# A change to a kernel

A Trainium2 kernel in Tile. Each change is traced through the code before it is run; then its result is given, and at the end why.

## The inputs

The reference program's inputs, by name, type and shape:

~~~text
x: float32 [4, 512, 512]
ctx_2048: float32 [4, 1024, 512]
mask_BxS2_bf1: bool [4, 1024]
L0_attn_wq_comp: float32 [512, 128]
L0_attn_wq_up: float32 [128, 2048]
L0_attn_wk: float32 [512, 128]
L0_attn_wv: float32 [512, 128]
L0_attn_q_norm_w: float32 [128]
L0_attn_k_norm_w: float32 [128]
L0_attn_sink_logit: float32 [16]
L0_attn_out_w1: float32 [4, 512, 512]
L0_attn_out_w2: float32 [2048, 512]
L0_xattn_Wq: float32 [512, 512]
L0_xattn_Wk: float32 [512, 128]
L0_xattn_Wv: float32 [512, 128]
L0_xattn_Wo: float32 [512, 512]
L0_ffn_w_gate: float32 [2048, 512]
L0_ffn_w_up: float32 [2048, 512]
L0_ffn_w_down: float32 [512, 2048]
~~~

## The kernel

This version passes the check below. Lines that stand in the diff are not repeated here, as marked.

~~~python
import math
from contextlib import ExitStack
import numpy as np
import concourse.bass as bass
import concourse.tile as tile
from concourse import mybir
from concourse.bass import ts
# ... lines 8 to 13 stand in the diff
AF = mybir.ActivationFunctionType
ALU = mybir.AluOpType
AX = mybir.AxisListType
PSUM = bass.MemoryType.PSUM
P = 128
B, T, D = 4, 512, 512
NT = B * T // P
QT = T // P
DC = D // P
G = 4
HG = 4
HEADS = G * HG
KEYS = 1024
KT = KEYS // P
DH = 32
FF = 2048
FC = FF // P
LN_EPS = 1e-5
RMS_EPS = 1e-6
Q_EPS = 1e-5
NEG = -1e30
# ... lines 35 to 49 stand in the diff
    const = ctx.enter_context(tc.tile_pool(name="const", bufs=1))
    resid = ctx.enter_context(tc.tile_pool(name="resid", bufs=1))
    small = ctx.enter_context(tc.tile_pool(name="small", bufs=4))
    xres = resid.tile([P, NT, D], F32, name="xres")
    for b in range(B):
        nc.sync.dma_start(
            out=xres[:, b * QT:(b + 1) * QT, :], in_=x[b].rearrange("(t p) d -> p t d", p=P)
        )
    ident = const.tile([P, P], F32, name="ident")
    make_identity(nc, ident)
    neghalf = const.tile([P, QT], F32, name="neghalf")
    nc.gpsimd.memset(neghalf, -0.5)
    def power_neg_half(dst, src):
        nc.gpsimd.tensor_tensor(dst, src, neghalf[:, :src.shape[1]], ALU.pow)
    def layernorm_stats(t0, n):
        stats = small.tile([P, QT, 6], F32, name="stats")
        mv = small.tile([P, QT, 2], F32, name="mv")
        veps = small.tile([P, QT], F32, name="veps")
        rstd = small.tile([P, QT], F32, name="rstd")
        for i in range(n):
            nc.vector.bn_stats(stats[:, i, :], xres[:, t0 + i, :])
            nc.vector.bn_aggr(mv[:, i, :], stats[:, i, :])
        nc.vector.tensor_scalar(veps[:, :n], mv[:, :n, 1], LN_EPS, None, ALU.add)
        power_neg_half(rstd[:, :n], veps[:, :n])
        return mv, rstd
    def normalize(dst, t, i, mv, rstd):
        nc.vector.tensor_scalar(
            dst, xres[:, t, :], mv[:, i, 0:1], rstd[:, i:i + 1], ALU.subtract, ALU.mult
        )
    def transpose_rows(pool, src, dst, tag="tr", copy=None):
        ps = pool.tile([P, DC, P], F32, tag=tag, name="tr_ps")
        for c in range(DC):
            nc.tensor.transpose(ps[:, c, :], src[:, ts(c, P)], ident)
        (copy or nc.scalar.copy)(dst, ps)
    with tc.tile_pool(name="aw", bufs=1) as aw, tc.tile_pool(name="akv", bufs=1) as akv:
        wqc_sb = aw.tile([P, DC, P], F32, name="wqc_sb")
        nc.sync.dma_start(out=wqc_sb, in_=wq_comp.rearrange("(c p) n -> p c n", p=P))
        wkv_sb = aw.tile([P, DC, 2 * P], F32, name="wkv_sb")
        nc.sync.dma_start(out=wkv_sb[:, :, 0:P], in_=wk.rearrange("(c p) n -> p c n", p=P))
        nc.sync.dma_start(out=wkv_sb[:, :, P:2 * P], in_=wv.rearrange("(c p) n -> p c n", p=P))
        cos_sb = aw.tile([P, QT, 64], F32, name="cos_sb")
        nc.sync.dma_start(out=cos_sb, in_=c_cos.rearrange("(t p) n -> p t n", p=P))
        sin_sb = aw.tile([P, QT, 64], F32, name="sin_sb")
        nc.sync.dma_start(out=sin_sb, in_=c_sin.rearrange("(t p) n -> p t n", p=P))
        wqu_sb = aw.tile([P, HEADS * P], F32, name="wqu_sb")
        nc.sync.dma_start(out=wqu_sb, in_=wq_up)
        kw_col = aw.tile([P, 1], F32, name="kw_col")
        nc.sync.dma_start(out=kw_col, in_=k_norm_w.rearrange("(p o) -> p o", o=1))
        qw_col = aw.tile([P, 1], F32, name="qw_col")
        nc.sync.dma_start(out=qw_col, in_=q_norm_w.rearrange("(p o) -> p o", o=1))
        nc.vector.tensor_scalar(qw_col, qw_col, 1.0 / math.sqrt(P), None, ALU.mult)
        sink_sb = aw.tile([P, HEADS], F32, name="sink_sb")
        nc.sync.dma_start(out=sink_sb, in_=sink.partition_broadcast(P))
        nsink_sb = aw.tile([P, HEADS], F32, name="nsink_sb")
        nc.vector.tensor_scalar(nsink_sb, sink_sb, -1.0, None, ALU.mult)
        older = aw.tile([P, P], F32, name="older")
        nc.gpsimd.memset(older, 0.0)
        nc.gpsimd.affine_select(
            out=older, in_=older, compare_op=ALU.is_ge, fill=1.0, base=0,
            pattern=[[-1, P]], channel_multiplier=1,
        )
        older_t = aw.tile([P, P], F32, name="older_t")
        nc.gpsimd.memset(older_t, 1.0)
        nc.gpsimd.affine_select(
            out=older_t, in_=older_t, compare_op=ALU.is_gt, fill=0.0, base=0,
            pattern=[[-1, P]], channel_multiplier=1,
        )
        newer_t = aw.tile([P, P], F32, name="newer_t")
        nc.gpsimd.memset(newer_t, 0.0)
        nc.gpsimd.affine_select(
            out=newer_t, in_=newer_t, compare_op=ALU.is_gt, fill=1.0, base=0,
            pattern=[[-1, P]], channel_multiplier=1,
        )
        neg_sb = aw.tile([P, P], F32, name="neg_sb")
        nc.gpsimd.memset(neg_sb, NEG)
        def heads(ap):
            return ap.unsqueeze(1).to_broadcast([P, HG, P])
        qcT = akv.tile([P, B * T], F32, name="qcT")
        kT = akv.tile([P, B * T], F32, name="kT")
        v_sb = akv.tile([P, NT, P], F32, name="v_sb")
        def rope_norm(work, dst, src, n, qt):
            sq = work.tile([P, n, P], F32, tag=f"sq{n}", name="sq")
            nc.scalar.activation(sq, src, AF.Square)
            ss = small.tile([P, HG], F32, tag="ss", name="ss")
            nc.vector.tensor_reduce(ss[:, :n], sq, AX.X, ALU.add)
            nc.vector.tensor_scalar(ss[:, :n], ss[:, :n], 1.0 / P, RMS_EPS, ALU.mult, ALU.add)
            rs = small.tile([P, HG], F32, tag="rs", name="rs")
            power_neg_half(rs[:, :n], ss[:, :n])
            def cols(t, lo, hi):
                return t[:, qt, lo:hi].unsqueeze(1).to_broadcast([P, n, hi - lo])
            ra = work.tile([P, n, 64], F32, tag=f"ra{n}", name="ra")
            rb = work.tile([P, n, 64], F32, tag=f"rb{n}", name="rb")
            nc.vector.tensor_tensor(ra, src[:, :, 0:64], cols(cos_sb, 0, 64), ALU.mult)
            nc.vector.tensor_tensor(rb[:, :, 0:32], src[:, :, 32:64], cols(sin_sb, 0, 32), ALU.mult)
            nc.vector.tensor_tensor(rb[:, :, 32:64], src[:, :, 0:32], cols(sin_sb, 32, 64), ALU.mult)
            nc.vector.tensor_tensor(ra, ra, rb, ALU.add)
            by = rs[:, :n].unsqueeze(2).to_broadcast([P, n, 64])
            nc.vector.tensor_tensor(dst[:, :, 0:64], ra, by, ALU.mult)
            nc.vector.tensor_tensor(dst[:, :, 64:P], src[:, :, 64:P], by, ALU.mult)
        with tc.tile_pool(name="a1", bufs=2) as a1, \
                tc.tile_pool(name="a1p", bufs=2, space=PSUM) as a1p:
            for b in range(B):
                hT = a1.tile([P, DC, T], F32, name="hT")
                mv, rstd = layernorm_stats(b * QT, QT)
                for i in range(QT):
                    h = a1.tile([P, D], F32, name="h")
                    normalize(h, b * QT + i, i, mv, rstd)
                    transpose_rows(a1p, h, hT[:, :, ts(i, P)])
                qc_ps = a1p.tile([P, T], F32, name="qc_ps")
                for c in range(DC):
                    nc.tensor.matmul(
                        qc_ps, lhsT=wqc_sb[:, c, :], rhs=hT[:, c, :], start=(c == 0), stop=(c == DC - 1)
                    )
                nc.scalar.copy(qcT[:, ts(b, T)], qc_ps)
                kn = a1.tile([P, QT, P], F32, name="kn")
                for i in range(QT):
                    kv_ps = a1p.tile([P, 2, P], F32, name="kv_ps")
                    for c in range(DC):
                        nc.tensor.matmul(
                            kv_ps, lhsT=hT[:, c, ts(i, P)], rhs=wkv_sb[:, c, :],
                            start=(c == 0), stop=(c == DC - 1),
                        )
                    nc.scalar.copy(v_sb[:, b * QT + i, :], kv_ps[:, 1, :])
                    rope_norm(a1, kn[:, i:i + 1, :], kv_ps[:, 0:1, :], 1, i)
                ktr = a1p.tile([P, QT, P], F32, tag="tr_ps", name="ktr")
                for i in range(QT):
                    nc.tensor.transpose(ktr[:, i, :], kn[:, i, :], ident)
                nc.vector.tensor_scalar(
                    kT[:, ts(b, T)], ktr.rearrange("p t k -> p (t k)"), kw_col, None, ALU.mult
                )
        with tc.tile_pool(name="a2w", bufs=2) as a2w, \
                tc.tile_pool(name="a2", bufs=2) as a2, \
                tc.tile_pool(name="a2mm", bufs=2, space=PSUM) as mm, \
                tc.tile_pool(name="a2tr", bufs=1, space=PSUM) as trp, \
                tc.tile_pool(name="a2sc", bufs=2, space=PSUM) as scp:
            def scores(g, b, qt):
                q_ps = mm.tile([P, HG, P], F32, tag="mm", name="q_ps")
                nc.tensor.matmul(
                    q_ps, lhsT=qcT[:, ts(b * QT + qt, P)], rhs=wqu_sb[:, ts(g, HG * P)],
                    start=True, stop=True,
                )
                qn = a2.tile([P, HG, P], F32, name="qn")
                rope_norm(a2, qn, q_ps, HG, qt)
                tr = trp.tile([P, HG, P], F32, tag="qtr", name="qtr")
                for h in range(HG):
                    nc.tensor.transpose(tr[:, h, :], qn[:, h, :], ident)
                qT = a2.tile([P, HG, P], F32, name="qT")
                nc.vector.tensor_scalar(qT, tr, qw_col, None, ALU.mult)
                sc = scp.tile([P, HG, 2 * P], F32, name="sc")
                first = 1 if qt == 0 else 0
                at = (b * QT + qt - 1 + first) * P
                for h in range(HG):
                    nc.tensor.matmul(
                        sc[:, h, first * P:], lhsT=qT[:, h, :], rhs=kT[:, at:(b * QT + qt + 1) * P],
                        start=True, stop=True,
                    )
                return sc
            def attend(g, b, qt, sc, attnT):
                s = a2.tile([P, HG, P], F32, name="s")
                nc.scalar.copy(s, sc[:, :, P:2 * P])
                nc.vector.copy_predicated(
                    s, heads(older.bitcast(U32)), heads(neg_sb) if qt == 0 else sc[:, :, 0:P]
                )
                nm = small.tile([P, HG], F32, tag="nm", name="nm")
                nc.vector.tensor_reduce(nm, s, AX.X, ALU.max, negate=True)
                nc.vector.tensor_tensor(nm, nm, nsink_sb[:, ts(g, HG)], ALU.min)
                p = a2.tile([P, HG, P], F32, name="p")
                den = small.tile([P, HG], F32, tag="den", name="den")
                for h in range(HG):
                    nc.scalar.activation(
                        p[:, h, :], s[:, h, :], AF.Exp, bias=nm[:, h:h + 1], accum_out=den[:, h:h + 1]
                    )
                es = small.tile([P, HG], F32, tag="es", name="es")
                nc.vector.tensor_tensor(es, nm, sink_sb[:, ts(g, HG)], ALU.add)
                nc.scalar.activation(es, es, AF.Exp)
                nc.vector.tensor_tensor(den, den, es, ALU.add)
                nc.vector.reciprocal(den, den)
                nc.vector.tensor_tensor(p, p, den.unsqueeze(2).to_broadcast([P, HG, P]), ALU.mult)
                ptr = trp.tile([P, HG, P], F32, tag="ptr", name="ptr")
                for h in range(HG):
                    nc.tensor.transpose(ptr[:, h, :], p[:, h, :], ident)
                pT = a2.tile([P, 2, HG, P], F32, name="pT")
                nc.vector.tensor_tensor(pT[:, 1], ptr, heads(newer_t), ALU.mult)
                if qt > 0:
                    nc.vector.tensor_tensor(pT[:, 0], ptr, heads(older_t), ALU.mult)
                av = mm.tile([P, HG, P], F32, tag="mm", name="av")
                t = b * QT + qt
                nc.tensor.matmul(av, lhsT=v_sb[:, t, :], rhs=pT[:, 1], start=True, stop=(qt == 0))
                if qt > 0:
                    nc.tensor.matmul(av, lhsT=v_sb[:, t - 1, :], rhs=pT[:, 0], start=False, stop=True)
                nc.scalar.copy(attnT[:, :, ts(qt, P)], av)
            def project(b, attnT, w1, w2):
                y1T = a2.tile([P, DC, T], F32, name="y1T", bufs=1)
                for oc in range(DC):
                    y1 = mm.tile([P, T], F32, tag="mm", name="y1")
                    for h in range(HG):
                        nc.tensor.matmul(
                            y1, lhsT=w1[:, h, ts(oc, P)], rhs=attnT[:, h, :],
                            start=(h == 0), stop=(h == HG - 1),
                        )
                    nc.scalar.copy(y1T[:, oc, :], y1)
                for qt in range(QT):
                    y2 = mm.tile([P, D], F32, tag="mm", name="y2")
                    for oc in range(DC):
                        nc.tensor.matmul(
                            y2, lhsT=y1T[:, oc, ts(qt, P)], rhs=w2[:, oc, :],
                            start=(oc == 0), stop=(oc == DC - 1),
                        )
                    t = b * QT + qt
                    nc.vector.tensor_tensor(xres[:, t, :], y2, xres[:, t, :], ALU.add)
            waiting = None
            units = [(g, b, qt) for g in range(G) for b in range(B) for qt in range(QT)]
            sc = scores(*units[0])
            for n, (g, b, qt) in enumerate(units):
                if b == 0 and qt == 0:
                    w1 = a2w.tile([P, HG, D], F32, name="w1")
                    nc.sync.dma_start(out=w1, in_=out_w1[g].rearrange("(c p) o -> p c o", p=P))
                    w2 = a2w.tile([P, DC, D], F32, name="w2")
                    nc.sync.dma_start(
                        out=w2, in_=out_w2[g * D:(g + 1) * D].rearrange("(c p) o -> p c o", p=P)
                    )
                if qt == 0:
                    attnT = a2.tile([P, HG, T], F32, name="attnT")
                after = scores(*units[n + 1]) if n + 1 < len(units) else None
                attend(g, b, qt, sc, attnT)
                sc = after
                if qt == 0 and waiting is not None:
                    project(*waiting)
                if qt == QT - 1:
                    waiting = (b, attnT, w1, w2)
            project(*waiting)
# ... lines 281 to 447 stand in the diff
    had = cw.tile([P, P], F32, name="had")
    nc.sync.dma_start(out=had, in_=c_had)
    ones = cw.tile([P, P], F32, name="ones")
    nc.gpsimd.memset(ones, 1.0)
    wgT = cw.tile([P, DC, FF], BF16, name="wgT")
    wuT = cw.tile([P, DC, FF], BF16, name="wuT")
    wdT = cw.tile([P, FC, D], BF16, name="wdT")
    steps = cw.tile([P, 3], F32, name="steps")
    with tc.tile_pool(name="c1", bufs=2) as c1, tc.tile_pool(name="c1p", bufs=2, space=PSUM) as c1p:
        for n, (w, dst) in enumerate(((w_gate, wgT), (w_up, wuT), (w_down, wdT))):
            nr, ncol = w.shape[0] // P, w.shape[1]
            raw = c1.tile([P, nr, ncol], F32, tag="raw", name="wraw")
            part = small.tile([P, 4], F32, tag="part", name="part")
            cut = nr // 4
            for k in range(4):
                nc.sync.dma_start(
                    out=raw[:, k * cut:(k + 1) * cut, :],
                    in_=w[k * cut * P:(k + 1) * cut * P].rearrange("(c p) n -> p c n", p=P),
                )
                nc.vector.tensor_reduce(
                    part[:, k:k + 1], raw[:, k * cut:(k + 1) * cut, :], AX.XY, ALU.add,
                    apply_absolute_value=True,
                )
            tot_ps = c1p.tile([P, 4], F32, name="tot_ps")
            nc.tensor.matmul(tot_ps, lhsT=ones, rhs=part, start=True, stop=True)
            mean = small.tile([P, 1], F32, tag="mean", name="mean")
            nc.vector.tensor_reduce(mean, tot_ps, AX.X, ALU.add)
            nc.vector.tensor_scalar(mean, mean, 1.0 / (FF * D), Q_EPS, ALU.mult, ALU.max)
            nc.vector.tensor_scalar(steps[:, n:n + 1], mean, 1.0 / 128.0, None, ALU.mult)
            inv = small.tile([P, 1], F32, tag="inv", name="inv")
            nc.vector.reciprocal(inv, mean)
            tern = c1.tile([P, nr, ncol], BF16, tag="tern", name="tern")
            for k in range(4):
                r = raw[:, k * cut:(k + 1) * cut, :]
                nc.vector.tensor_scalar(r, r, inv, -1.0, ALU.mult, ALU.max)
                nc.vector.tensor_scalar(r, r, 1.0, MAGIC, ALU.min, ALU.add)
                nc.vector.tensor_scalar(
                    tern[:, k * cut:(k + 1) * cut, :], r, MAGIC, None, ALU.subtract
                )
            step = min(8, nr)
            for c in range(ncol // P):
                for r0 in range(0, nr, step):
                    ps = c1p.tile([P, step, P], BF16, name="wtr")
                    for r in range(step):
                        nc.tensor.transpose(ps[:, r, :], tern[:, r0 + r, ts(c, P)], ident_b)
                    nc.scalar.copy(
                        dst[:, c, r0 * P:(r0 + step) * P], ps.rearrange("p r q -> p (r q)")
                    )
    with tc.tile_pool(name="c2", bufs=2) as c2, \
            tc.tile_pool(name="cgu", bufs=4, space=PSUM) as gup, \
            tc.tile_pool(name="ctr", bufs=2, space=PSUM) as ctr, \
            tc.tile_pool(name="cmm", bufs=2, space=PSUM) as cmm:
        def quantize(dst, src, tmp, amax, factor):
            inv = small.tile([P, 1], F32, tag="qinv", name="qinv")
            nc.vector.reciprocal(inv, amax)
            nc.vector.tensor_scalar(inv, inv, 128.0 * factor, None, ALU.mult)
            nc.vector.tensor_scalar(tmp, src, inv, MAGIC, ALU.mult, ALU.add)
            nc.vector.tensor_scalar(dst, tmp, MAGIC, 127.0, ALU.subtract, ALU.min)
        def rows_in(t, mv, rstd, i):
            h = c2.tile([P, D], F32, name="h3")
            normalize(h, t, i, mv, rstd)
            amax = small.tile([P, 1], F32, tag="amax", name="amax")
            nc.vector.tensor_reduce(amax, h, AX.X, ALU.max, apply_absolute_value=True)
            nc.vector.tensor_scalar(amax, amax, Q_EPS, None, ALU.max)
            xq = c2.tile([P, D], BF16, name="xq")
            quantize(xq, h, h, amax, 1.0)
            sgu = small.tile([P, 2], F32, tag="sgu", name="sgu")
            nc.vector.tensor_scalar(sgu, steps[:, 0:2], amax, None, ALU.mult)
            ps = ctr.tile([P, DC, P], BF16, tag="tr", name="xq_ps")
            for c in range(DC):
                nc.tensor.transpose(ps[:, c, :], xq[:, ts(c, P)], ident_b)
            xqT = c2.tile([P, DC, P], BF16, name="xqT")
            nc.vector.tensor_copy(xqT, ps)
            return xqT, sgu
        def gated(xqT, sgu):
            mid = c2.tile([P, FF], F32, name="mid")
            for n in range(FF // 512):
                g_ps = gup.tile([P, 512], F32, tag="gu", name="g_ps")
                u_ps = gup.tile([P, 512], F32, tag="gu", name="u_ps")
                for acc, w in ((g_ps, wgT), (u_ps, wuT)):
                    for c in range(DC):
                        nc.tensor.matmul(
                            acc, lhsT=xqT[:, c, :], rhs=w[:, c, ts(n, 512)],
                            start=(c == 0), stop=(c == DC - 1),
                        )
                sl = c2.tile([P, 512], F32, name="sl")
                nc.scalar.activation(sl, g_ps, AF.Silu, scale=sgu[:, 0:1])
                nc.vector.scalar_tensor_tensor(
                    mid[:, ts(n, 512)], u_ps, sgu[:, 1:2], sl, ALU.mult, ALU.mult
                )
            return mid
        def transform(mid):
            ya = c2.tile([P, FC, P], F32, name="ya")
            yb = c2.tile([P, FC, P], F32, name="yb")
            for q in range(FC // 4):
                mT = c2.tile([P, 4, P], F32, name="mT")
                transpose_rows(ctr, mid[:, ts(q, 512)], mT)
                y_ps = cmm.tile([P, 4, P], F32, tag="mm", name="y_ps")
                for k in range(4):
                    nc.tensor.matmul(y_ps[:, k, :], lhsT=mT[:, k, :], rhs=had, start=True, stop=True)
                nc.scalar.copy(ya[:, 4 * q:4 * q + 4, :], y_ps)
            src, dst = ya, yb
            for s in (1, 2, 4, 8):
                a, o = (
                    z.rearrange("p (n two s) i -> p n two (s i)", two=2, s=s) for z in (src, dst)
                )
                nc.vector.tensor_tensor(o[:, :, 0, :], a[:, :, 0, :], a[:, :, 1, :], ALU.add)
                nc.vector.tensor_tensor(o[:, :, 1, :], a[:, :, 0, :], a[:, :, 1, :], ALU.subtract)
                src, dst = dst, src
            y, tmp = (z.rearrange("p f i -> p (f i)") for z in (src, dst))
            amax = small.tile([P, 1], F32, tag="amax2", name="amax2")
            nc.vector.tensor_reduce(amax, y, AX.X, ALU.max, apply_absolute_value=True)
            nc.vector.tensor_scalar(amax, amax, HAD_SCALE, Q_EPS, ALU.mult, ALU.max)
            yq = c2.tile([P, FF], BF16, name="yq")
            quantize(yq, y, tmp, amax, HAD_SCALE)
            sd = small.tile([P, 1], F32, tag="sd", name="sd")
            nc.vector.tensor_tensor(sd, steps[:, 2:3], amax, ALU.mult)
            return yq, sd
        def down(t, yq, sd):
            yqT = c2.tile([P, FC, P], BF16, name="yqT")
            for q in range(2):
                ps = ctr.tile([P, 8, P], BF16, tag="tr", name="yq_ps")
                for k in range(8):
                    nc.tensor.transpose(ps[:, k, :], yq[:, ts(8 * q + k, P)], ident_b)
                nc.scalar.copy(yqT[:, 8 * q:8 * q + 8, :], ps)
            d_ps = cmm.tile([P, D], F32, tag="mm", name="d_ps")
            for f in range(FC):
                nc.tensor.matmul(
                    d_ps, lhsT=yqT[:, f, :], rhs=wdT[:, f, :], start=(f == 0), stop=(f == FC - 1)
                )
            res = c2.tile([P, D], F32, name="res")
            nc.vector.scalar_tensor_tensor(res, d_ps, sd, xres[:, t, :], ALU.mult, ALU.add)
            b, i = divmod(t, QT)
            nc.sync.dma_start(out=out[b, i * P:(i + 1) * P, :], in_=res)
        rows_q, mids, trans = {}, {}, {}
        for n in range(NT + 3):
            if n < NT:
                if n % QT == 0:
                    mv, rstd = layernorm_stats(n, QT)
                rows_q[n] = rows_in(n, mv, rstd, n % QT)
            if 0 <= n - 1 < NT:
                mids[n - 1] = gated(*rows_q.pop(n - 1))
            if 0 <= n - 2 < NT:
                trans[n - 2] = transform(mids.pop(n - 2))
            if 0 <= n - 3 < NT:
                down(n - 3, *trans.pop(n - 3))
def _shape_constants():
    f = np.float32
    inv = (f(1.0) / f(10000.0) ** (np.arange(0, 64, 2, dtype=f) / f(64))).astype(f)
    ang = np.arange(T, dtype=f)[:, None] * inv[None, :]
    cos, sin = np.cos(ang).astype(f), np.sin(ang).astype(f)
    had = np.ones((1, 1), f)
# ... lines 600 to 613 stand in the diff
    "x", "ctx_2048", "mask_BxS2_bf1", "L0_attn_wq_comp", "L0_attn_wq_up", "L0_attn_wk", "L0_attn_wv",
    "L0_attn_q_norm_w", "L0_attn_k_norm_w", "L0_attn_sink_logit", "L0_attn_out_w1", "L0_attn_out_w2",
    "L0_xattn_Wq", "L0_xattn_Wk", "L0_xattn_Wv", "L0_xattn_Wo",
    "L0_ffn_w_gate", "L0_ffn_w_up", "L0_ffn_w_down",
]
def kernel(**inputs):
    import concourse.bacc as _bacc
    import concourse.tile as _tile
    from concourse.bass_utils import run_bass_kernel_spmd as _run
    nc = _bacc.Bacc("TRN2", target_bir_lowering=False, num_devices=1)
    arrays, args = {}, []
    given = {name: np.ascontiguousarray(inputs[name]) for name in _INS}
    given["mask_BxS2_bf1"] = given["mask_BxS2_bf1"].view(np.uint8)
    for name, a in {**given, **_shape_constants()}.items():
        a = np.ascontiguousarray(a)
        arrays[f"in_{name}"] = a
        args.append(
            nc.dram_tensor(f"in_{name}", a.shape, mybir.dt.from_np(a.dtype), kind="ExternalInput").ap()
        )
    args.append(nc.dram_tensor("out_0", (B, T, D), F32, kind="ExternalOutput").ap())
    with _tile.TileContext(nc) as tc:
        decoder_layer(tc, *args)
    r = _run(nc, [arrays], core_ids=[0])
    return r.results[0]["out_0"]
~~~

## The check

Each version is built for the chip and then run in the instruction-level simulator with its race detector on. The run must end, and the outputs must be finite and agree with the reference within bounds. A version can fail by a data race, a semaphore race, a deadlock, NaN or inf, wrong values, a read of memory that it has not written, or a refusal by the build. The simulator fills memory that was never written with NaN and refuses most reads of bytes that still belong to an earlier tile. Tile gives a tile its slot at its first write; tiles of one tag take their slots in the order in which the code first writes them, while other ready work may be reordered; a deadlock over slots is found when the kernel is built.

## Change 1, to the kernel above

~~~diff
--- before.py
+++ after.py
@@ -8,6 +8,7 @@
 from concourse.masks import make_identity
 from concourse._compat import with_exitstack
 F32 = mybir.dt.float32
+F32R = mybir.dt.float32r
 BF16 = mybir.dt.bfloat16
 U32 = mybir.dt.uint32
 U8 = mybir.dt.uint8
@@ -35,15 +36,14 @@
 FAR = -(2.0 ** 100)
 MAGIC = 12582912.0
 HAD_SCALE = float(np.float32(1.0 / np.sqrt(FF)))
-R_POS, R_MASK, R_OFF = DH, DH + 1, DH + 2
-BLOCKS = (0, 64)
+R_POS, R_OFF, R_TOP = 3 * DH, 3 * DH + 2, 3 * DH + 3
 @with_exitstack
 def decoder_layer(
     ctx: ExitStack,
     tc: tile.TileContext,
     x, context, mask, wq_comp, wq_up, wk, wv, q_norm_w, k_norm_w, sink, out_w1, out_w2,
     xWq, xWk, xWv, xWo, w_gate, w_up, w_down,
-    c_cos, c_sin, c_had, c_qrows, c_ones, c_pos,
+    c_cos, c_sin, c_had, c_qrows, c_pos,
     out,
 ):
     nc = tc.nc
@@ -281,167 +281,262 @@
     with tc.tile_pool(name="bw", bufs=1) as bw, \
             tc.tile_pool(name="b1", bufs=1) as b1, \
             tc.tile_pool(name="b2", bufs=2) as b2, \
-            tc.tile_pool(name="bmisc", bufs=1, space=PSUM) as misc, \
-            tc.tile_pool(name="bsc", bufs=2, space=PSUM) as scp, \
-            tc.tile_pool(name="bpt", bufs=2, space=PSUM) as ptp, \
+            tc.tile_pool(name="bp", bufs=5) as bp, \
+            tc.tile_pool(name="bsm", bufs=2, space=PSUM) as smp, \
+            tc.tile_pool(name="bst", bufs=2, space=PSUM) as stp, \
             tc.tile_pool(name="bo", bufs=1, space=PSUM) as op:
         wk_sb = bw.tile([P, DC, P], F32, name="wk_sb")
         nc.sync.dma_start(out=wk_sb, in_=xWk.rearrange("(c p) n -> p c n", p=P))
         wv_sb = bw.tile([P, DC, P], F32, name="wv_sb")
         nc.sync.dma_start(out=wv_sb, in_=xWv.rearrange("(c p) n -> p c n", p=P))
-        wq_sb = bw.tile([P, DC, D], F32, name="wq_sb")
-        nc.sync.dma_start(out=wq_sb, in_=xWq.rearrange("(c p) n -> p c n", p=P))
-        wo_sb = bw.tile([P, DC, D], F32, name="wo_sb")
-        nc.sync.dma_start(out=wo_sb, in_=xWo.rearrange("(c p) n -> p c n", p=P))
-        mask_u8 = bw.tile([B, KEYS], U8, name="mask_u8")
+        wq_sb = bw.tile([P, HG, DC, P], F32, name="wq_sb")
+        for hh in range(HG):
+            for c in range(DC):
+                nc.sync.dma_start(
+                    out=wq_sb[:, hh, c].rearrange("p (g d) -> p g d", d=DH),
+                    in_=xWq[ts(c, P)].rearrange("p (g h d) -> p h g d", h=HG, d=DH)[:, hh],
+                )
+        wo_sb = bw.tile([P, HG, D], F32, name="wo_sb")
+        for g in range(G):
+            nc.sync.dma_start(
+                out=wo_sb[g * DH:(g + 1) * DH],
+                in_=xWo[g * P:(g + 1) * P].rearrange("(h d) n -> d h n", d=DH),
+            )
+        ones32 = bw.tile([P, DH], F32, name="ones32")
+        nc.gpsimd.memset(ones32, 1.0)
+        mask_u8 = b1.tile([B, KEYS], U8, tag="h2T", name="mask_u8")
         nc.sync.dma_start(out=mask_u8, in_=mask)
-        rows = bw.tile([B, 2, KEYS], F32, name="rows")
-        nc.sync.dma_start(out=rows[:, 0, :], in_=c_pos.partition_broadcast(B))
-        mask_f = rows[:, 1, :]
+        pos_f = b2.tile([B, KEYS], F32, tag="kL", name="pos_f")
+        nc.sync.dma_start(out=pos_f, in_=c_pos.partition_broadcast(B))
+        rows = bw.tile([32 + B, KEYS], F32R, name="rows")
+        mask_f = b1.tile([B, KEYS], F32, tag="cxT", name="mask_f")
         nc.vector.tensor_copy(mask_f, mask_u8)
         some = bw.tile([B, 1], F32, name="some")
         nc.vector.tensor_reduce(some, mask_f, AX.X, ALU.max)
         nc.vector.tensor_scalar(mask_f, mask_f, 1.0, -FAR, ALU.subtract, ALU.mult)
-        nc.vector.tensor_scalar(mask_f, mask_f, some, None, ALU.mult)
-        nc.vector.tensor_scalar(rows[:, 0, :], rows[:, 0, :], some, None, ALU.mult)
-        some_ps = misc.tile([P, B], F32, tag="misc", name="some_ps")
+        nc.vector.tensor_scalar(rows[32:32 + B, :], mask_f, some, None, ALU.mult)
+        nc.vector.tensor_scalar(rows[0:B, :], pos_f, some, None, ALU.mult)
+        some_ps = smp.tile([P, B], F32, tag="sm", name="some_ps")
         nc.tensor.matmul(
             some_ps, lhsT=some.to_broadcast([B, P]), rhs=ident[:B, :B], start=True, stop=True
         )
         some_all = bw.tile([P, B], F32, name="some_all")
         nc.vector.tensor_copy(some_all, some_ps)
-        qas, kas = [], []
+        def move(out, in_):
+            nc.sync.dma_start(out=out.bitcast(F32), in_=in_.bitcast(F32))
+        qss = []
+        for hh in range(HG):
+            qs = bw.tile([P, G, T], F32R, name=f"qs{hh}")
+            cq = b1.tile([R_OFF - R_POS + 1, G, T], F32, tag="h2T", name="cq")
+            nc.sync.dma_start(out=cq, in_=c_qrows[hh])
+            cqr = b1.tile([R_OFF - R_POS + 1, G, T], F32R, tag="cxT", name="cqr")
+            nc.vector.tensor_copy(cqr, cq)
+            move(qs[R_POS:R_OFF + 1, :, :], cqr)
+            qss.append(qs)
+        kss = []
+        one_f = b1.tile([2, KEYS], F32R, tag="kH", name="one_f")
+        nc.gpsimd.memset(one_f.bitcast(F32), 1.0)
         for n in range(2):
-            qa = b1.tile([P, HEADS, T], F32, name=f"qa{n}")
-            ka = b1.tile([P, 2, KEYS], F32, name=f"ka{n}")
-            nc.gpsimd.memset(qa, 0.0)
-            nc.gpsimd.memset(ka, 0.0)
-            for j, lo in enumerate(BLOCKS):
-                nc.sync.dma_start(out=ka[lo + R_OFF:lo + R_OFF + 1, :, :], in_=c_ones)
-                for g in range(j, G, 2):
-                    nc.sync.dma_start(
-                        out=qa[lo + R_POS:lo + R_OFF + 1, ts(g, HG), :], in_=c_qrows[:, ts(g, HG), :]
-                    )
-            qas.append(qa)
-            kas.append(ka)
+            ks = bw.tile([P, G, KEYS], F32R, name=f"ks{n}")
+            for g in range(G):
+                move(ks[R_TOP:R_TOP + 2, g, :], one_f)
+            kss.append(ks)
+        def transpose4(src, dst, copy):
+            ps = smp.tile([P, DC, P], F32, tag="sm", name="tr_ps")
+            for c in range(DC):
+                nc.tensor.transpose(ps[:, c, :], src[:, ts(c, P)], ident)
+            copy(dst, ps)
         def keys_values(b):
-            ka = kas[b % 2]
+            ks = kss[b % 2]
+            kH = b1.tile([P, KEYS], F32R, name="kH")
+            kL = b2.tile([P, KEYS], F32R, name="kL")
             va = b2.tile([P, KT, P], F32, name="va")
-            for lo in BLOCKS:
-                for r, row in ((R_POS, 0), (R_MASK, 1)):
-                    nc.sync.dma_start(
-                        out=ka[lo + r:lo + r + 1, :, :],
-                        in_=rows[b:b + 1, row, :].unsqueeze(1).to_broadcast([1, 2, KEYS]),
-                    )
+            kv[b] = ks, kL, va
+            for g in range(G):
+                for r, row in ((R_POS, b), (R_POS + 1, b), (R_OFF, 32 + b)):
+                    move(ks[r:r + 1, g, :], rows[row:row + 1, :])
             for hf in range(2):
-                cx = b1.tile([P, QT, D], F32, name="cx")
-                nc.sync.dma_start(
-                    out=cx, in_=context[b, hf * T:(hf + 1) * T].rearrange("(t p) d -> p t d", p=P)
-                )
                 cxT = b1.tile([P, DC, T], F32, name="cxT")
                 for i in range(QT):
-                    transpose_rows(
-                        misc, cx[:, i, :], cxT[:, :, ts(i, P)], tag="misc",
-                        copy=nc.vector.tensor_copy if i % 2 else nc.scalar.copy,
-                    )
-                k_ps = misc.tile([P, T], F32, tag="misc", name="k_ps")
+                    cx = b2.tile([P, D], F32, name="cx")
+                    at = hf * T + i * P
+                    nc.sync.dma_start(out=cx, in_=context[b, at:at + P])
+                    transpose4(
+                        cx, cxT[:, :, ts(i, P)],
+                        nc.vector.tensor_copy if i % 2 else nc.scalar.copy,
+                    )
+                    yield
+                k_ps = smp.tile([P, T], F32, tag="sm", name="k_ps")
                 for c in range(DC):
                     nc.tensor.matmul(
                         k_ps, lhsT=wk_sb[:, c, :], rhs=cxT[:, c, :], start=(c == 0), stop=(c == DC - 1)
                     )
-                for g in range(G):
-                    lo = BLOCKS[g % 2]
-                    nc.vector.tensor_scalar(
-                        ka[lo:lo + DH, g // 2, ts(hf, T)], k_ps[g * DH:(g + 1) * DH, :],
-                        some_all[g * DH:(g + 1) * DH, b:b + 1], None, ALU.mult,
-                    )
-                v_ps = misc.tile([P, QT, P], F32, tag="misc", name="v_ps")
+                at = ts(hf, T)
+                nc.scalar.activation(kH[:, at], k_ps, AF.Copy, scale=some_all[:, b:b + 1])
+                nc.vector.scalar_tensor_tensor(
+                    kL[:, at], k_ps, some_all[:, b:b + 1], kH[:, at].bitcast(F32),
+                    ALU.mult, ALU.subtract,
+                )
+                yield
+                v_ps = smp.tile([P, QT, P], F32, tag="sm", name="v_ps")
                 for i in range(QT):
                     for c in range(DC):
                         nc.tensor.matmul(
                             v_ps[:, i, :], lhsT=cxT[:, c, ts(i, P)], rhs=wv_sb[:, c, :],
                             start=(c == 0), stop=(c == DC - 1),
                         )
+                    if i % 2:
+                        yield
                 nc.scalar.copy(va[:, hf * QT:(hf + 1) * QT, :], v_ps)
-            return ka, va
-        def queries(b):
-            qa = qas[b % 2]
+            for g in range(G):
+                for r, src in ((0, kH), (32, kL), (64, kH)):
+                    move(ks[r:r + DH, g, :], src[g * DH:(g + 1) * DH, :])
+            yield
+        def rows_of(b):
             hT = b1.tile([P, DC, T], F32, name="h2T")
+            hTs[b] = hT
             mv, rstd = layernorm_stats(b * QT, QT)
             for i in range(QT):
-                h = b2.tile([P, D], F32, name="h2")
+                h = b1.tile([P, D], F32, name="h2")
                 normalize(h, b * QT + i, i, mv, rstd)
-                transpose_rows(misc, h, hT[:, :, ts(i, P)], tag="misc")
-            for g in range(G):
-                q_ps = misc.tile([P, T], F32, tag="misc", name="q2_ps")
-                for c in range(DC):
-                    nc.tensor.matmul(
-                        q_ps, lhsT=wq_sb[:, c, ts(g, P)], rhs=hT[:, c, :],
-                        start=(c == 0), stop=(c == DC - 1),
-                    )
-                lo = BLOCKS[g % 2]
-                for hh in range(HG):
-                    dst = qa[lo:lo + DH, g * HG + hh, :]
-                    src = q_ps[hh * DH:(hh + 1) * DH, :]
-                    if hh % 2:
-                        nc.scalar.activation(dst, src, AF.Copy, scale=1.0 / math.sqrt(DH))
-                    else:
-                        nc.vector.tensor_scalar(dst, src, 1.0 / math.sqrt(DH), None, ALU.mult)
-            return qa
-        def context_scores(ka, qa, qt, h):
-            sc = scp.tile([P, KEYS], F32, name="sc2")
-            for n in range(2):
-                nc.tensor.matmul(
-                    sc[:, ts(n, T)], lhsT=qa[:, h, ts(qt, P)], rhs=ka[:, h // HG // 2, ts(n, T)],
-                    start=True, stop=True,
-                )
-            return sc
-        def weigh(va, sc, h, den, o_ps):
-            nm = small.tile([P, 1], F32, tag="nm2", name="nm2")
-            nc.vector.tensor_reduce(nm, sc, AX.X, ALU.max, negate=True)
-            p = b2.tile([P, KEYS], F32, name="p2")
-            nc.scalar.activation(p, sc, AF.Exp, bias=nm, accum_out=den[:, h:h + 1])
-            pT = b2.tile([P, KT, P], F32, name="pT2")
-            for n, copy in enumerate((nc.scalar.copy, nc.vector.tensor_copy)):
-                ps = ptp.tile([P, KT // 2, P], F32, name="pT_ps")
-                for k in range(KT // 2):
-                    nc.tensor.transpose(ps[:, k, :], p[:, ts(n * KT // 2 + k, P)], ident)
-                copy(pT[:, n * KT // 2:(n + 1) * KT // 2, :], ps)
-            g = h // HG
-            for kt in range(KT):
-                nc.tensor.matmul(
-                    o_ps[:, h, :], lhsT=pT[:, kt, :], rhs=va[:, kt, ts(g, DH)],
-                    start=(kt == 0), stop=(kt == KT - 1),
-                )
-        def output(t, den, o_ps):
-            nc.vector.reciprocal(den, den)
-            o = b2.tile([P, HEADS, DH], F32, name="o2")
-            nc.vector.tensor_tensor(o, o_ps, den.unsqueeze(2).to_broadcast([P, HEADS, DH]), ALU.mult)
-            oT = b2.tile([P, DC, P], F32, name="oT")
-            transpose_rows(misc, o.rearrange("p h d -> p (h d)"), oT, tag="misc")
-            y_ps = misc.tile([P, D], F32, tag="misc", name="xo_ps")
+                transpose4(h, hT[:, :, ts(i, P)], nc.scalar.copy)
+                yield
+        def queries(b, hh):
+            qs = qss[hh]
+            qH = b2.tile([P, T], F32R, name="qH")
+            qL = b2.tile([P, T], F32R, name="qL")
+            q_ps = smp.tile([P, T], F32, tag="sm", name="q2_ps")
             for c in range(DC):
                 nc.tensor.matmul(
-                    y_ps, lhsT=oT[:, c, :], rhs=wo_sb[:, c, :], start=(c == 0), stop=(c == DC - 1)
-                )
-            nc.vector.tensor_tensor(xres[:, t, :], y_ps, xres[:, t, :], ALU.add)
-        state = [(*keys_values(0), queries(0))]
-        units = [(b, qt, h) for b in range(B) for qt in range(QT) for h in range(HEADS)]
-        sc = context_scores(state[0][0], state[0][2], 0, 0)
-        for n, (b, qt, h) in enumerate(units):
-            if (qt, h) == (2, 0) and b + 1 < B:
-                state.append((*keys_values(b + 1), queries(b + 1)))
-            if h == 0:
-                den = small.tile([P, HEADS], F32, tag="den2", name="den2")
-                o_ps = op.tile([P, HEADS, DH], F32, name="o_ps")
-            after = None
-            if n + 1 < len(units):
-                nb, nqt, nh = units[n + 1]
-                after = context_scores(state[nb][0], state[nb][2], nqt, nh)
-            weigh(state[b][1], sc, h, den, o_ps)
-            sc = after
-            if h == HEADS - 1:
-                output(b * QT + qt, den, o_ps)
+                    q_ps, lhsT=wq_sb[:, hh, c], rhs=hTs[b][:, c, :],
+                    start=(c == 0), stop=(c == DC - 1),
+                )
+            nc.scalar.activation(qH, q_ps, AF.Copy, scale=1.0 / math.sqrt(DH))
+            nc.vector.scalar_tensor_tensor(
+                qL, q_ps, 1.0 / math.sqrt(DH), qH.bitcast(F32), ALU.mult, ALU.subtract
+            )
+            for g in range(G):
+                for r, src in ((0, qH), (32, qH), (64, qL)):
+                    move(qs[r:r + DH, g, :], src[g * DH:(g + 1) * DH, :])
+            qLs[b, hh] = qL
+            nms[b, hh] = small.tile([P, QT, G, 2], F32, tag="nm2", name="nm2")
+        def row_max(b, hh, qt, g, hf):
+            s_ps = smp.tile([P, T], F32, tag="sm", name="s_ps")
+            nc.tensor.matmul(
+                s_ps, lhsT=qss[hh][0:R_TOP, g, ts(qt, P)], rhs=kv[b][0][0:R_TOP, g, ts(hf, T)],
+                start=True, stop=True,
+            )
+            nc.vector.tensor_reduce(
+                nms[b, hh][:, qt, g, hf:hf + 1], s_ps, AX.X, ALU.max, negate=True
+            )
+        def shift(b, hh):
+            nm = nms[b, hh]
+            full = small.tile([P, QT, G], F32, tag="nm3", name="nm3")
+            nc.vector.tensor_reduce(full, nm, AX.X, ALU.min)
+            halves = small.tile([P, QT, G, 2], F32, tag="nmh", name="nmh")
+            hi = halves[:, :, :, 0]
+            nc.vector.tensor_copy(hi.bitcast(F32R), full)
+            nc.vector.tensor_tensor(halves[:, :, :, 1], full, hi, ALU.subtract)
+            ps = smp.tile([2 * G, T], F32, tag="sm", name="nm_ps")
+            for qt in range(QT):
+                nc.tensor.transpose(
+                    ps[:, ts(qt, P)], halves[:, qt].rearrange("p g h -> p (g h)"), ident
+                )
+            nmT = b1.tile([2 * G, T], F32R, name="nmT")
+            nc.vector.tensor_copy(nmT, ps)
+            for g in range(G):
+                move(qss[hh][R_TOP:R_TOP + 2, g, :], nmT[2 * g:2 * g + 2, :])
+        def weights(b, hh, kt, j):
+            ks, kL, _ = kv[b]
+            st = stp.tile([P, 2, T], F32, name="st")
+            for i in range(2):
+                g = 2 * j + i
+                nc.tensor.matmul(
+                    st[:, i, :], lhsT=ks[0:R_TOP + 2, g, ts(kt, P)], rhs=qss[hh][0:R_TOP + 2, g, :],
+                    start=True, stop=False,
+                )
+            for i in range(2):
+                at = slice((2 * j + i) * DH, (2 * j + i + 1) * DH)
+                nc.tensor.matmul(
+                    st[:, i, :], lhsT=kL[at, ts(kt, P)], rhs=qLs[b, hh][at, :],
+                    start=False, stop=True,
+                )
+            p = bp.tile([P, 2, T], F32, name="p2")
+            nc.scalar.activation(p, st, AF.Exp)
+            return p
+        def weigh(b, kt, ps, o_ps, den_ps):
+            va = kv[b][2]
+            for acc, of in ((o_ps, va), (den_ps, None)):
+                for g in range(G):
+                    at = slice(g * DH, (g + 1) * DH)
+                    nc.tensor.matmul(
+                        acc[at, :], lhsT=ones32 if of is None else of[:, kt, at],
+                        rhs=ps[g // 2][:, g % 2, :], start=(kt == 0), stop=(kt == KT - 1),
+                    )
+        def finish_set(hh, o_ps, den_ps):
+            rec = b1.tile([P, T], F32, name="rec")
+            nc.vector.reciprocal(rec, den_ps)
+            oT = b2.tile([P, T], F32, tag=f"oT{hh}", name="oT", bufs=1)
+            nc.vector.tensor_tensor(oT, o_ps, rec, ALU.mult)
+            return oT
+        def output(b, oTs):
+            for qt in range(QT):
+                y_ps = smp.tile([P, D], F32, tag="sm", name="xo_ps")
+                for hh in range(HG):
+                    nc.tensor.matmul(
+                        y_ps, lhsT=oTs[hh][:, ts(qt, P)], rhs=wo_sb[:, hh, :],
+                        start=(hh == 0), stop=(hh == HG - 1),
+                    )
+                t = b * QT + qt
+                nc.vector.tensor_tensor(xres[:, t, :], y_ps, xres[:, t, :], ALU.add)
+        kv, hTs, qLs, nms = {}, {}, {}, {}
+        def ready(n):
+            b, hh = divmod(n, HG)
+            queries(b, hh)
+            yield
+            for g in range(G):
+                for qt in range(QT):
+                    for hf in range(2):
+                        row_max(b, hh, qt, g, hf)
+                        if hf:
+                            yield
+            shift(b, hh)
+        def batch(b):
+            yield from keys_values(b)
+            yield from rows_of(b)
+        def drain(*its):
+            for it in its:
+                for _ in it:
+                    pass
+        def take(it, n):
+            for _ in range(n):
+                next(it, None)
+        drain(batch(0), ready(0))
+        oTs, coming = {}, None
+        for n in range(B * HG):
+            b, hh = divmod(n, HG)
+            if hh == 1 and b + 1 < B:
+                coming = batch(b + 1)
+            follow = ready(n + 1) if n + 1 < B * HG else iter(())
+            o_ps = op.tile([P, T], F32, name="o_ps")
+            den_ps = op.tile([P, T], F32, name="den_ps")
+            before = None
+            for kt in range(KT):
+                take(follow, 3)
+                if coming is not None:
+                    take(coming, hh)
+                ps = [weights(b, hh, kt, j) for j in range(2)]
+                if before is not None:
+                    weigh(b, kt - 1, before, o_ps, den_ps)
+                before = ps
+            drain(follow)
+            weigh(b, KT - 1, before, o_ps, den_ps)
+            if hh == 2 and coming is not None:
+                drain(coming)
+                coming = None
+            oTs[hh] = finish_set(hh, o_ps, den_ps)
+            if hh == HG - 1:
+                output(b, oTs)
     cw = ctx.enter_context(tc.tile_pool(name="cw", bufs=1))
     ident_b = cw.tile([P, P], BF16, name="ident_b")
     nc.vector.tensor_copy(ident_b, ident)
@@ -600,14 +695,14 @@
     while had.shape[0] < P:
         had = np.block([[had, had], [had, -had]])
     slopes = (f(2.0 ** -0.5) ** np.arange(1, 17, dtype=f)).astype(f)
-    at = np.arange(T, dtype=f)
-    qrows = np.stack([np.stack([np.full(T, m, f), np.ones(T, f), -m * at]) for m in slopes], 1)
+    high = (slopes.view(np.uint32) & np.uint32(0xFFFFF000)).view(f)
+    parts = np.stack([high, slopes - high, np.ones(HEADS, f)])
+    qrows = np.repeat(parts.reshape(3, G, HG, 1).transpose(2, 0, 1, 3), T, 3)
     return {
         "c_cos": np.concatenate([cos, cos], 1),
         "c_sin": np.concatenate([-sin, sin], 1),
         "c_had": had,
         "c_qrows": qrows,
-        "c_ones": np.ones((1, 2, KEYS), f),
         "c_pos": np.arange(KEYS, dtype=f),
     }
 _INS = [
~~~

### Trace

1. Hunks in order.
 - Hunk 1: the alias `F32R`.
 - Hunk 2: `R_POS, R_OFF, R_TOP` become 96, 98, 99; `BLOCKS` and `c_ones` go.
 - Hunk 3, pools: `bp` (5), `bsm` (2), `bst` (2) and `bo` (1) replace `bmisc`, `bsc`, `bpt` and the old `bo`.
 - Hunk 3, setup: `wq_sb`, `wo_sb`, `rows`, `qss` and `kss` get new layouts. `mask_u8`, `cq` and `hT` share tag `h2T`; `mask_f`, `cqr` and `cxT` share `cxT`; `pos_f` shares `kL`; `one_f` shares `kH`.
 - Hunk 3, body: generators `batch` and `ready` are interleaved with `weights` and `weigh`. Scores are made transposed, with no transposes of p.
 - Hunk 4: `c_qrows` becomes `[HG, 3, G, T]`.

2. Names and shapes. `parts.reshape(3, G, HG, 1).transpose(2, 0, 1, 3)` repeated T gives (4,3,4,512), so `c_qrows[hh]` is (3,4,512), which matches `cq` with 98-96+1 = 3 rows. The signature and the returned dict both drop `c_ones`, so positions agree. `kv, hTs, qLs, nms` are bound before `drain(batch(0), ready(0))`. These hold.

3. Contraction rows. q rows are 0-31 qH, 32-63 qH, 64-95 qL, 96 slope high, 97 slope low, 98 one, 99-100 shift. k rows are kH, kL, kH, pos, pos, mask, one, one. The products are qH·kH + qH·kL + qL·kH + m·pos + mask + shift, and the second matmul adds kL·qL. The old `-m * at` row is constant over keys for one query, so softmax cancels it. Heads: `p (g h d) -> p h g d` at `hh` selects head 4g+hh, and slopes reshaped (G, HG) use the same index. `wo_sb` rows g*32+d at hh hold source row g*128+hh*32+d, and `oT` row g*32+d matches. The algebra is the old one.

4. Is the shift row right? `nms` holds the negated max of each half; `ALU.min` over the two gives minus the overall max. `halves` columns are 2g and 2g+1, the transpose gives 8 rows, and `nmT[2 * g:2 * g + 2, :]` lands in rows 99-100. Rounding the low part changes every key of a query equally, and `den_ps` sums the same p. No error survives the division. The max ignores kL·qL, which is tiny, so the exponential cannot overflow. A batch whose mask is all zero has `some` = 0, so all scores are 0 and weights are uniform, as before.

5. Is any unwritten byte read? `rows` partitions 4-31 are never written, but `move` reads only b and 32+b. `qs` rows 101-127 and the same `ks` rows are unwritten; reads stop at `R_TOP + 2` = 101. Rows 99-100 of `qs` are written in `shift`, and `drain(follow)` finishes that before the next `n`; `row_max` uses only `0:R_TOP`. Every read row has a writer in front of it.

6. Loop by hand. `ready` yields 1 + 16 = 17 times, and `take(follow, 3)` over 8 kt gives 24 calls, so `shift` is emitted at kt=5. `keys_values` yields (4+1+2)*2+1 = 15; hh=1 advances 8 and hh=2 calls for up to 16 more, then drains. At hh=2, kt=0 `take(follow, 3)` runs before `take(coming, hh)`, so `queries(b, 3)`, the last reader of `hT(b)`, precedes the first write of `hT(b+1)` in single-buffered `h2T`. At hh=3, `ready` reads `kv[b + 1]`, already drained. For n=15 `follow` is empty and `coming` is None. The order is sound.

7. Could `v_ps`, held across a yield, deadlock tag `sm` with 2 slots? It takes one slot, and `ready` then emits up to six `s_ps` before the next step. Each is freed by its own `tensor_reduce`, needing nothing from `v_ps`. Slots come from a free pool, so they cycle through the other one. All other `sm` tiles are filled and evacuated without a yield. No cycle is seen.

8. Other slots. `p2`: two of kt-1 plus two of kt, four of five live; `weigh(kt-1)` comes before the next pair. `kL` (2): pos_f, kL(0), then kL(1) in pos_f's slot; kL(2) comes in batch 1, when kL(0) is done. `qL` alternates n and n+1. `qss[hh]` is rewritten four sets later, except at n=3, which writes qs0, last read at n=0. `o_ps` and `den_ps` at bufs=1 are first rewritten after `finish_set`. `oT{hh}` is consumed by `output(b)` first.

9. PSUM: sm 2, st 2×2, o_ps 1, den_ps 1 = 8 banks. Is accumulation safe? `start=True` for i=0 and i=1 hits different banks; then row-tile matmuls add with `start=False`, g=2j to one bank and g=2j+1 to the other. The Trainium skill's PSUM page says different row tiles must not write one bank at once. Here neighbouring row tiles write different banks, and a whole-height matmul to the other bank sits between the two writes of one bank. In `weigh`, four column tiles share a bank in different quadrants, which that page allows, and `first_mm` clears per quadrant.

10. SBUF, bytes per partition, padded to 32.
 - const 544; xres 32768.
 - small: the first four tags 192, five attention tags 160, nm2/nm3/nmh 320, eight later tags 256: 928 × 4 = 3712.
 - bw: 4096 + 16384 + 128 + 4096 + 64 + 32768 (qs) + 32768 (ks) = 90304.
 - b1: 8192 + 8192 + 4096 + 2048·3 = 26624.
 - b2: 8192 + 8192 + 4096·3 + 8192 (oT) = 36864.
 - bp: 5·4096 = 20480.
 The sum is 211296 against about 208 KiB, leaving about 1,500. It fits, though narrowly.

11. Operand legality. `move` bitcasts both sides to F32, so the sync DMA makes no cast, which the skill's DMA page reserves for GpSimd. `scalar_tensor_tensor` has one PSUM tensor. `tensor_tensor(oT, o_ps, rec)` has one PSUM input. `rows[32:32 + B, :]` is written from partition 0, both quadrant starts. Output and operand starts at 96 are listed as legal tile positions. Does F32R demand rounded producers? `cqr`, `kH`, `kL`, `qH`, `qL`, `rows` and `nmT` are all written as F32R, and 1.0 is exact. The skill does not say whether a builder check sees through the bitcast DMA; that remains a residue.

12. Forecast. No certain fault was found. The riskiest access is the reuse of `h2T` by `hT(b+1)`, closed by `take(follow, 3)` standing before `take(coming, hh)`. The residual risks are the SBUF margin and a builder rule on F32R operands, both of which would be refusals. A pass is expected.

Verdict before the run: it passes the check (chance of passing: 77 in 100).

### Result

The version passed the check. It also gave the right result on a Trainium2 chip.

## Why change 1 passed

A near version deadlocked:

~~~text
DeadlockException: Deadlock detected!
Tile cx_7651 (needed by I-7652, InstDMACopy from kernel.py::363) is waiting for a slot of tag 'cx' (without tag= or offset=, a tile's tag is its name) of pool 'b2' (bufs=2); all of that tag's slots are held by cx_7587, cx_7595.
Tile h2T_6516 (needed by I-6538, InstTensorCopy from kernel.py::348) is waiting for a slot of tag 'h2T' (without tag= or offset=, a tile's tag is its name) of pool 'b1' (bufs=1); all of that tag's slots are held by h2T_5594.
Tile tr_ps_6585 (needed by I-6586, InstMatmult from kernel.py::347) is waiting for a slot of tag 'sm' of pool 'bsm' (bufs=2); all of that tag's slots are held by tr_ps_6533, tr_ps_6577.
[cut]
~~~

From that version to this one:

~~~diff
--- before.py
+++ after.py
@@ -523,7 +523,7 @@
             before = None
             for kt in range(KT):
-                if coming is not None and hh < 3:
-                    take(coming, 2)
                 take(follow, 3)
+                if coming is not None:
+                    take(coming, hh)
                 ps = [weights(b, hh, kt, j) for j in range(2)]
                 if before is not None:
~~~

The weakest place is tag `h2T`, with one slot: `rows_of(b + 1)` first writes the new `hT` while `queries(b, 3)` still has to read the old one. `keys_values` yields 15 times, so the 16th advance of `coming` makes that write. `take(coming, hh)` gives 8 advances at hh=1 and two per trip at hh=2, so the 16th falls at hh=2, kt=3. `queries(b, 3)` is emitted at hh=2, kt=0. The old tile's last read comes first.

In the near version `take(coming, 2)` spent 16 advances at hh=1 and wrote the new `hT` at kt=7. At hh=2, kt=0 it emitted two more rows before `take(follow, 3)`.

The message fits: h2T_6516 waits for h2T_5594. tr_ps_6533 and tr_ps_6577, likely the first two rows' transposes whose copies need the new `hT`, hold both `sm` slots, and tr_ps_6585, likely the third row's, waits. The `q_ps` of `queries(b, 3)` shares `sm` and comes later in the code, so the read that would free h2T_5594 cannot start. The stall on `cx` is likely downstream.

The deciding rule, from the checker's statement: tiles of one tag are first written in code order.

The trace in hindsight. Step 6 decided it: it found the `h2T` risk and the counts 15, 8 and 16. Step 12, like the "so" in step 6, credits the wrong line: "closed by `take(follow, 3)` standing before `take(coming, hh)`". By those counts the pace closes it: even with the two lines swapped, the write stays at kt=3, after kt=0 (not run).

Step 8, "rewritten four sets later, except at n=3": every `qss[hh]` is rewritten during the third set after its use; n=4 writes qs1, last read at n=1.

Step 9, "a whole-height matmul to the other bank sits between": true for i=0 only; for i=1 the 32-row `kL` matmul of i=0 sits there.

Step 10 recounts to 211296. The result settles its margin and step 11's F32R doubt, which rested on unknown builder behaviour.

To carry over. When generators interleave work that shares single-slot tags, count the advances up to the first write of the next tile and compare with the trip that emits the old tile's last read. Check too whether tiles waiting on that write can hold every slot the read needs.
